# A change to a kernel

A Trainium2 kernel in raw Bass. Each change is traced through the code before it is run; then its result is given, and at the end why.

## The inputs

From the reference program:

~~~python
kernel_name = 'mk_flamingo_gated_d4_seqx_r8_634b9e'
~~~

The reference program's inputs, by name, type and shape:

~~~text
x: float32 [8, 128, 512]
ctx_4096: float32 [8, 128, 512]
pos_BxS2: int32 [8, 128]
mask_BxSxS2_ik0: int32 [8, 128, 128]
g_xattn: float32 [4]
g_ffn: float32 [4]
L0_xattn_Wq: float32 [1536, 512]
L0_xattn_Wk: float32 [384, 512]
L0_xattn_Wv: float32 [384, 512]
L0_xattn_Wo: float32 [512, 1536]
L0_ffn_W_base: float32 [512, 512]
L0_ffn_gate_W: float32 [8, 512]
L0_ffn_A: float32 [8, 8, 512]
L0_ffn_B: float32 [8, 512, 8]
L1_ffn_W_base: float32 [512, 512]
L1_ffn_b_base: float32 [512]
L1_ffn_enc0: float32 [32, 512]
L1_ffn_enc1: float32 [8, 512]
L1_ffn_coefs0: float32 [3, 512, 32]
L1_ffn_coefs1: float32 [3, 512, 8]
L1_ffn_mask0: bool [3, 512, 32]
L1_ffn_mask1: bool [3, 512, 8]
L2_xattn_Wq: float32 [512, 4096]
L2_xattn_Wk: float32 [512, 1024]
L2_xattn_Wv: float32 [512, 1024]
L2_xattn_Wo: float32 [4096, 512]
L2_ffn_W_base: float32 [512, 512]
L2_ffn_b_base: float32 [512]
L2_ffn_W_router: float32 [8, 512]
L2_ffn_lora_A: float32 [8, 16, 512]
L2_ffn_lora_B: float32 [8, 512, 16]
L3_xattn_Wq: float32 [4096, 512]
L3_xattn_Wk: float32 [1024, 512]
L3_xattn_Wv: float32 [1024, 512]
L3_xattn_Wd: float32 [512, 4096]
L3_ffn_W_base: float32 [512, 512]
L3_ffn_b_base: float32 [512]
L3_ffn_W_gate: float32 [8, 512]
L3_ffn_W_thr: float32 [512]
L3_ffn_b_thr: float32 [1]
L3_ffn_A_w: float32 [8, 16, 512]
L3_ffn_B_w: float32 [8, 512, 16]
~~~

## The kernel

This version passes the check below. Parts that the changes do not touch are left out, as marked.

~~~python
from contextlib import ExitStack
import numpy as np
import concourse.bass as bass
from concourse import mybir
from concourse.alu_op_type import AluOpType as ALU
F32 = mybir.dt.float32
F32R = mybir.dt.float32r
I32 = mybir.dt.int32
U8 = mybir.dt.uint8
ACT = mybir.ActivationFunctionType
X_AXIS = mybir.AxisListType.X
B, P, D = 8, 128, 512
T = B * P
# ... lines 14 to 19 stand in the diff
LN_EPS = 1e-5
FILL_ROPE = {3: [("K", 0), ("Q", 0)], 4: [("Q", 1), ("W", 0)], 5: [("V", 0), ("Q", 2)], 6: [("Q", 3)]}
# ... lines 22 to 25 left out
FF_START = {0: 5, 1: 0, 2: 5, 3: 5}
FF_NEXT = {1: "A2", 2: "A3"}
PROLOGUE, NOW, BEFORE = range(3)
class Layer:
    def __init__(self, name, groups, hd, sources, rope, gate):
        self.name, self.groups, self.hd, self.sources, self.rope, self.gate = name, groups, hd, sources, rope, gate
# ... lines 32 to 34 left out
        self.scale = float(hd) ** -0.5
        self.keys = sources * P
        self.weight_tiles = 10 * groups
        self.first = {b: sum(len(self.fill[k]) for k in range(3, b)) for b in range(3, 9)}
# ... lines 39 to 50 left out
        base = self.kinds(want, b, when != NOW) + inside
        return base if when == PROLOGUE else self.kinds_group(want) * g + base
    def tile(self, g, b, k, when=NOW):
        base = (self.off[b] if when == NOW else self.first[b]) + k
# ... lines 55 to 69 left out
def build(nc, inp, out):
    ctx = ExitStack()
    with ctx:
        sem = lambda name: ctx.enter_context(nc.semaphore(name))
# ... lines 74 to 78 left out
        def at(name, shape, dt, offset):
            return nc.alloc_sbuf_tensor_at(name, shape, dt, offset=offset)
        def new(name, shape, dt):
            size = int(np.prod(shape[1:])) * (1 if dt == U8 else 4)
            return at(name, shape, dt, region(size))
        x = new("x", [P, B, D], F32)
        r_xt = region(2 * 16384)
        xt_hi = at("xt_hi", [P, C, T], F32R, r_xt)
        xt_lo = at("xt_lo", [P, C, T], F32R, r_xt + 16384)
        ct_hi = new("ct_hi", [P, C, T], F32R)
        ct_lo = new("ct_lo", [P, C, T], F32R)
        r_wq, r_wkv, r_wo = region(16384), region(8192), region(16384)
        r_q, r_k, r_v, r_pt = region(32768), region(16384), region(12288), region(10240)
        raw = new("raw", [P, RAW, RAW_COLS], F32)
        probs = new("probs", [P, GH * 2 * P], F32)
        ot_hi = new("ot_hi", [P, GH * P], F32R)
        ot_lo = new("ot_lo", [P, GH * P], F32R)
        vt = new("vt", [P, HALF * P], F32)
        xn = new("xn", [P, 2, D], F32)
        bias = new("bias", [P, D], F32)
        consts = new("consts", [P, 2 * P + NE + C], F32)
        ident, blk = consts[:, 0:P], consts[:, P:2 * P]
        iota8, pidx = consts[:, 2 * P:2 * P + NE], consts[:, 2 * P + NE:]
        kc = new("kc", [P, B, 16], F32)
        gates = new("gates", [P, 8], F32)
        tg = new("tg", [P, 8], F32)
        stats = new("stats", [P, 2, 6], F32)
        mv = new("mv", [P, 2, 2], F32)
        ve = new("ve", [P, 2], F32)
        rstd = new("rstd", [P, 2], F32)
        minus_half = new("minus_half", [P, 1], F32)
        fill = new("fill", [P, 2], F32)
        negmax = new("negmax", [P, 2, GH], F32)
# ... lines 112 to 118 stand in the diff
        Lq = [Layer("L0", 4, 96, 2, False, 0), Layer("L2", 8, 128, 1, True, 4), Layer("L3", 8, 128, 1, True, 6)]
        for L in Lq:
# ... lines 121 to 125 left out
            L.wkv_hi = at(f"wkv_hi{n}", [P, 2, C, hd], F32R, r_wkv)
            L.wkv_lo = at(f"wkv_lo{n}", [P, 2, C, hd], F32R, r_wkv + 4096)
            L.wo_hi = at(f"wo_hi{n}", [P, GH, D], F32R, r_wo)
            L.wo_lo = at(f"wo_lo{n}", [P, GH, D], F32R, r_wo + 8192)
            L.q_hi = at(f"q_hi{n}", [P, GH, T], F32R, r_q)
            L.q_lo = at(f"q_lo{n}", [P, GH, T], F32R, r_q + 16384)
# ... lines 132 to 146 left out
        wt_hi = at("wt_hi", [P, C, D], F32R, r_wq)
        wt_lo = at("wt_lo", [P, C, D], F32R, r_wq + 8192)
        FF = []
        for f, er, extra in ((0, 64, 0), (1, 0, 0), (2, 128, 0), (3, 128, 2)):
# ... lines 151 to 163 stand in the diff
        kt_lo = at("kt_lo", [P, 2, C, P], F32R, r_pt + 4096)
        kvm = at("kvm", [P, P], F32, r_pt + 8192)
# ... lines 166 to 172 left out
        sel = at("sel", [P, B, B * 8], F32R, r_wkv)
        spread = at("spread", [B * 8, B, P], F32R, r_wkv + 2048)
# ... lines 175 to 189 left out
        ps = ctx.enter_context(nc.psum_tensor("ps", [P, 8, 512], F32))
        S_BANK, T_BANK, O_BANK, Y_BANK = 2, 4, 6, 7
        for L in Lq:
# ... lines 193 to 197 left out
            L.s_w = sem(f"{L.name}_w")
# ... lines 199 to 218 left out
        w_done = sem("w_done")
# ... lines 220 to 222 left out
        g_in, g_tanh = sem("g_in"), sem("g_tanh")
        ln_var, ln_rstd, ln_xn = sem("ln_var"), sem("ln_rstd"), sem("ln_xn")
# ... lines 225 to 231 stand in the diff
        cn_in = [sem(f"cn_in{j}") for j in range(2)]
        k_nmax, k_exp, k_t, k_head, k_done = (sem("k_nmax"), sem("k_exp"), sem("k_t"),
# ... lines 234 to 246 left out
        for phase, tiles in (("A0", Lq[0].weight_tiles), ("F0", 6), ("F1", C), ("A2", Lq[1].weight_tiles),
                             ("F2", 6), ("A3", Lq[2].weight_tiles), ("F3", 6)):
            order.append((phase, n, tiles))
            n += tiles
        W_BASE = {phase: first for phase, first, _ in order}
        LN = {"A0": 0, "F0": 8, "A1": 16, "F1": 24, "A2": 32, "F2": 40, "A3": 48, "F3": 56}
# ... lines 253 to 258 stand in the diff
            return s, n
# ... lines 260 to 263 left out
        def triple(pe, dst, l_hi, l_lo, r_hi, r_lo, start, stop):
            pe.matmul(dst, l_hi, r_hi, start=start, stop=False)
            pe.matmul(dst, l_hi, r_lo, start=False, stop=False)
            return pe.matmul(dst, l_lo, r_hi, start=False, stop=stop)
        block = ctx.enter_context(nc.Block())
        @block.sync
        def _(sp):
            def load_tile(base, n_static, per_loop, i, src, cols, parts=P):
                k = base + n_static
                if k >= RAW:
                    sp.wait_ge(w_done, k - RAW + 1 + per_loop * i)
                sp.dma_start(raw[0:parts, k % RAW, 0:cols], src).then_inc(raw_in[k % RAW], 16)
            def attention(L):
                base, wp, wo = W_BASE["A" + L.name[1]], inp[L.name + "_proj"], inp[L.name + "_out"]
                for t in range(6):
                    if L.name == "L0" and t == RAW:
                        for b in range(B):
                            sp.dma_start(cn_raw[:, b], inp["ctx"][b]).then_inc(cn_in[b // 4], 16)
                    load_tile(base, t, 0, 0, wp[0, t], C * L.hd)
                def group(i, last):
                    for h in range(GH):
                        load_tile(base, 6 + h, 10, i, wo[bass.ts(i, 1), h][0] if not isinstance(i, int) else wo[i, h],
                                  D, L.hd)
                    if not last:
                        for t in range(6):
                            load_tile(base, 10 + t, 10, i,
# ... lines 290 to 294 left out
            def feed_forward(f):
                base = W_BASE[f"F{f}"]
                if f >= 1:
# ... lines 298 to 307 stand in the diff
                sp.dma_start(x[:, b, :], inp["x"][b]).then_inc(x_in[b // 2], 16)
            sp.dma_start(gates[:], inp["gates"].broadcast_to([P, 8])).then_inc(g_in, 16)
            sp.dma_start(bthr[:], inp["b_thr"].broadcast_to([P, 1])).then_inc(g_in, 16)
            for c in range(C):
                sp.dma_start(ct_raw[:, c, :], inp["ctx_t"][c]).then_inc(ct_in, 16)
# ... lines 313 to 316 left out
            sp.dma_start(tab_raw[:], inp["rope2"]).then_inc(tab_in, 16)
            sp.dma_start(pos_i[:], inp["pos"].broadcast_to([P, T])).then_inc(pos_in, 16)
            sp.dma_start(four[:], inp["fourier"]).then_inc(four_in, 16)
            sp.dma_start(cf_in[:], inp["F1_coef"]).then_inc(four_in, 16)
            sp.dma_start(cm_in[:], inp["F1_mask"]).then_inc(four_in, 16)
            sp.dma_start(enc[:], inp["F1_enc"]).then_inc(four_in, 16)
            sp.dma_start(sel_in[:], inp["sel"]).then_inc(sel_dma, 16)
            sp.dma_start(spread_in[:], inp["spread"]).then_inc(sel_dma, 16)
            feed_forward(1)
            sp.wait_ge(oh_mm, C)
            sp.dma_start(mask_in[:], inp["mask"]).then_inc(m_in, 16)
            sp.dma_start(causal[:], inp["causal"]).then_inc(m_in, 16)
# ... lines 329 to 331 left out
            sp.dma_start(rot3[:], inp["rope3"]).then_inc(rot3_in, 16)
# ... lines 333 to 339 left out
        def _(pe):
            def norm_transpose(phase, b):
                n = LNT[phase] + b
                pe.wait_ge(ln_xn, LN[phase] + b + 1)
                if n >= 2:
                    pe.wait_ge(ln_done, n - 1)
                for c in range(C):
                    mm = pe.transpose(ps[:, b % 2, c * P:(c + 1) * P], xn[:, b % 2, c * P:(c + 1) * P], ident)
                mm.then_inc(ln_t, 1)
            def attention(L, phase):
                base, hd, after = W_BASE[phase], L.hd, "F" + phase[1]
# ... lines 351 to 406 left out
                def heads_out(b, i):
# ... lines 408 to 410 left out
                    for s in range(L.sources):
                        mm = triple(pe, ps[0:hd, O_BANK, :], L.v_hi[:, b, s], L.v_lo[:, b, s],
                                    L.pt_hi[:, s], L.pt_lo[:, s], s == 0, s == L.sources - 1)
                    mm.then_inc(L.s_o, 1)
                def out_proj(b, i):
# ... lines 416 to 419 left out
                    for h in range(GH):
                        mm = triple(pe, ps[:, Y_BANK, :], ot_hi[0:hd, h * P:(h + 1) * P],
# ... lines 422 to 460 left out
                group(L.groups - 1, True)
# ... lines 462 to 479 stand in the diff
                        mm = triple(pe, ps[:, 4 + b % 4, :], xt_hi[:, c, rows], xt_lo[:, c, rows],
# ... lines 481 to 497 stand in the diff
                        norm_transpose(FF_NEXT[f], s - 11)
            def l1_keys(s):
                if s <= B:
                    if s < B:
# ... lines 502 to 505 left out
                        for c in range(C):
                            mm = pe.transpose(ps[:, 2 + b % 2, c * P:(c + 1) * P],
                                              probs[:, b % 2 * D + c * P:b % 2 * D + (c + 1) * P], ident)
                        mm.then_inc(k_t, 1)
                    if s >= 1:
# ... lines 511 to 514 left out
                        for c in range(C):
                            mm = triple(pe, ps[:, 4 + b % 2, 0:P], kt_hi[:, b % 2, c], kt_lo[:, b % 2, c],
                                        ct_hi[:, c, b * P:(b + 1) * P], ct_lo[:, c, b * P:(b + 1) * P],
                                        c == 0, c == C - 1)
                        mm.then_inc(k_kv, 1)
            def l1_denominators():
                pe.wait_ge(sel_done, 1)
                for b in range(B):
                    pe.wait_ge(a_done, b + 1)
                    pe.matmul(ps[0:B * 8, 2, :], sel[:, b], e_hi[:, b], start=b == 0, stop=False)
                    mm = pe.matmul(ps[0:B * 8, 2, :], sel[:, b], e_lo[:, b], start=False, stop=b == B - 1)
# ... lines 526 to 540 left out
            def rope_tables():
                pe.wait_ge(tab_done, 1)
                for c in range(C):
                    pe.wait_ge(oh, c + 1)
                    for t in range(2):
                        for half in range(2):
                            bank, tok = 4 + 2 * t + half, slice(half * 512, (half + 1) * 512)
# ... lines 548 to 588 left out
        def _(v):
            links = [0]
            def link(ins):
                links[0] += 1
                ins.then_inc(chain, 1)
                v.wait_ge(chain, links[0])
            def norm_stats(phase, b):
                n = LN[phase] + b
                link(v.bn_stats(stats[:, b % 2], x[:, b]))
                link(v.bn_aggr(mv[:, b % 2], stats[:, b % 2]))
                if n >= 2:
                    v.wait_ge(ln_rstd, n - 1)
                v.tensor_scalar(ve[:, b % 2:b % 2 + 1], mv[:, b % 2, 1:2], LN_EPS, None, ALU.add).then_inc(ln_var, 1)
            def norm_rows(phase, b):
                n = LN[phase] + b
                v.wait_ge(ln_rstd, n + 1)
                if phase != "A1" and b >= 2:
                    v.wait_ge(ln_t, LNT[phase] + b - 1)
                if phase == "A1" and b >= 2:
                    v.wait_ge(a_exp, b - 1)
                v.tensor_scalar(xn[:, b % 2], x[:, b], mv[:, b % 2, 0:1], rstd[:, b % 2:b % 2 + 1],
                                ALU.subtract, ALU.mult).then_inc(ln_xn, 1)
            def norm_tail(phase, b):
                n = LNT[phase] + b
                v.wait_ge(ln_head, n + 1)
                cols = slice(b * P, (b + 1) * P)
                v.tensor_tensor(xt_lo[:, :, cols], ps[:, b % 2, :].rearrange("p (c t) -> p c t", c=C),
                                xt_hi[:, :, cols], ALU.subtract).then_inc(ln_done, 1)
            def norm_step(phase, s):
                if 0 <= s < B:
                    norm_stats(phase, s)
                if 1 <= s <= B:
                    norm_rows(phase, s - 1)
                if 2 <= s < B + 2:
                    norm_tail(phase, s - 2)
            def attention(L, phase):
# ... lines 625 to 692 left out
                def residual(b, i):
                    v.wait_ge(L.s_y, B * i + b + 1)
                    v.scalar_tensor_tensor(out=x[:, b], in0=ps[:, Y_BANK, :], scalar=tg[:, L.gate:L.gate + 1],
                                           in1=x[:, b], op0=ALU.mult, op1=ALU.add).then_inc(L.s_x, 1)
                def group(i, last):
# ... lines 698 to 727 left out
                    residual(B - 1, i)
# ... lines 729 to 736 left out
                with v.Fori(0, L.groups - 1) as i:
# ... lines 738 to 825 stand in the diff
                    if s < B:
                        v.wait_ge(cn_in[s // 4], 64)
                        v.tensor_reduce(negmax[:, s % 2, s // 2:s // 2 + 1], cn_raw[:, s], X_AXIS, ALU.max,
                                        negate=True).then_inc(k_nmax, 1)
                    if 1 <= s <= B:
                        b = s - 1
                        v.wait_ge(k_head, b + 1)
                        v.tensor_tensor(kt_lo[:, b % 2], ps[:, 2 + b % 2, :].rearrange("p (c k) -> p c k", c=C),
                                        kt_hi[:, b % 2], ALU.subtract).then_inc(k_done, 1)
                    if s >= 2:
# ... lines 836 to 840 left out
                        v.tensor_reduce(kc[:, b], kvm[:].rearrange("p (g e) -> p e g", e=16), X_AXIS,
                                        ALU.add).then_inc(k_sum, 1)
            def l1_attention():
                for s in range(B + 2):
# ... lines 845 to 848 left out
                    if s >= 2:
                        b = s - 2
                        v.wait_ge(a_head, b + 1)
                        v.tensor_tensor(e_lo[:, b], probs[:, b % 2 * D:(b % 2 + 1) * D], e_hi[:, b],
                                        ALU.subtract).then_inc(a_done, 1)
# ... lines 854 to 878 left out
            for c in range(C):
                v.wait_ge(ct_head, c + 1)
                v.tensor_tensor(ct_lo[:, c], ct_raw[:, c], ct_hi[:, c], ALU.subtract).then_inc(ct_done, 1)
# ... lines 882 to 890 left out
            v.tensor_scalar(mask3[:, 0], causal[:], 0.0, None, ALU.is_equal).then_inc(m_done, 1)
# ... lines 892 to 898 left out
        def _(act):
            def norm_head(phase, b):
                n = LNT[phase] + b
                act.wait_ge(ln_t, n + 1)
                act.copy(xt_hi[:, :, b * P:(b + 1) * P],
                         ps[:, b % 2, :].rearrange("p (c t) -> p c t", c=C)).then_inc(ln_head, 1)
# ... lines 905 to 910 stand in the diff
                    dst = {0: L.wq_hi[:, 0], 1: L.wkv_hi[:, 0], 2: L.wq_hi[:, 1], 3: L.wkv_hi[:, 1],
                           4: L.wq_hi[:, 2], 5: L.wq_hi[:, 3]}[t]
                    weight_head(base, n_static, per_loop, i, dst.rearrange("p c d -> p (c d)"), C * hd)
                def head(b, k, i, when=NOW):
                    kind, n = L.fill[b][k]
                    half = L.half[b]
                    t, bank = L.tile(i, b, k, when)
                    m, a = L.index("KQ", i, b, k, when), L.index("KQ", 0, b, k, when) % 2
                    if kind == "W":
                        act.wait_ge(L.s_proj, t + 1)
                        act.copy(vt[0:hd], ps[0:hd, bank, :]).then_inc(L.s_w, 1)
# ... lines 922 to 940 left out
                def exps(b, i):
                    bank = S_BANK + (b % 2 if L.sources == 1 else 0)
                    act.wait_ge(L.s_nb, B * i + b + 1)
                    for h in range(GH):
                        at_ = h * L.keys
                        e = act.activation(probs[:, at_:at_ + L.keys],
                                           ps[:, bank + at_ // 512, at_ % 512:at_ % 512 + L.keys], ACT.Exp,
                                           bias=nbias[:, b % 2, h:h + 1], scale=L.scale,
                                           accum_out=sums[:, b % 2, h:h + 1])
                    e.then_inc(L.s_e, 1)
# ... lines 951 to 953 left out
                def o_head(b, i):
                    act.wait_ge(L.s_o, B * i + b + 1)
                    act.copy(ot_hi[0:hd], ps[0:hd, O_BANK, :]).then_inc(L.s_o_head, 1)
                def group(i, last):
                    for b in range(B):
# ... lines 959 to 975 left out
                        if b == 0:
                            act.wait_ge(L.s_x, B * i + 1)
                            for h in range(GH):
                                weight_head(base, 6 + h, 10, i, L.wo_hi[0:hd, h], D, hd)
                        elif not last:
                            for t in SPLIT_AT.get(b, []):
                                proj_weight(t, i, 10 + t, 10)
# ... lines 983 to 989 stand in the diff
                    o_head(B - 1, i)
# ... lines 991 to 1007 left out
                group(L.groups - 1, True)
# ... lines 1009 to 1035 stand in the diff
                if s <= B:
                    if s < B:
# ... lines 1038 to 1040 left out
                        act.activation(probs[:, s % 2 * D:(s % 2 + 1) * D], cn_raw[:, s], ACT.Exp,
                                       bias=negmax[:, s % 2, s // 2:s // 2 + 1],
                                       accum_out=sums[:, s % 2, s // 2:s // 2 + 1]).then_inc(k_exp, 1)
# ... lines 1044 to 1050 left out
            def l1_attention():
                act.wait_ge(tab_in, 16)
                act.copy(tab_hi[:], tab_raw[:]).then_inc(tab_head, 1)
                act.wait_ge(sel_dma, 32)
                act.copy(sel[:], sel_in[:]).then_inc(sel_done, 1)
                act.copy(spread[:], spread_in[:]).then_inc(sel_done, 1)
                for b in range(B):
# ... lines 1058 to 1060 left out
                    act.activation(probs[:, b % 2 * D:(b % 2 + 1) * D], xn[:, b % 2], ACT.Exp).then_inc(a_exp, 1)
                    act.wait_ge(a_exp, b + 1)
                    act.copy(e_hi[:, b], probs[:, b % 2 * D:(b % 2 + 1) * D]).then_inc(a_head, 1)
# ... lines 1064 to 1085 left out
            for c in range(C):
                act.copy(ct_hi[:, c], ct_raw[:, c]).then_inc(ct_head, 1)
# ... lines 1088 to 1100 left out
        def _(gp):
# ... lines 1102 to 1107 left out
                                 ALU.pow).then_inc(ln_rstd, 1)
            def weight_tail(base, n_static, per_loop, i, lo, hi, cols, parts=P):
# ... lines 1110 to 1115 stand in the diff
                    lo, hi = {0: (L.wq_lo[:, 0], L.wq_hi[:, 0]), 1: (L.wkv_lo[:, 0], L.wkv_hi[:, 0]),
                              2: (L.wq_lo[:, 1], L.wq_hi[:, 1]), 3: (L.wkv_lo[:, 1], L.wkv_hi[:, 1]),
                              4: (L.wq_lo[:, 2], L.wq_hi[:, 2]), 5: (L.wq_lo[:, 3], L.wq_hi[:, 3])}[t]
                    weight_tail(base, n_static, per_loop, i, lo.rearrange("p c d -> p (c d)"),
                                hi.rearrange("p c d -> p (c d)"), C * hd)
                def wo_tail(h, i):
                    weight_tail(base, 6 + h, 10, i, L.wo_lo[0:hd, h], L.wo_hi[0:hd, h], D, hd)
                def rotated(b, k, i, when):
                    return L.index("KQ", i, b, k, when), L.index("KQ", 0, b, k, when) % 2
                def add_up(b, k, i, when=NOW):
                    m, a = rotated(b, k, i, when)
                    gp.wait_ge(L.s_rope, m + 1)
                    gp.tensor_tensor(rope_a[:, a], rope_a[:, a], rope_b[:], ALU.add).then_inc(L.s_rsum, 1)
                def tail(b, k, i, when=NOW):
# ... lines 1130 to 1138 left out
                    gp.tensor_tensor(lo, rope_a[:, a], hi, ALU.subtract).then_inc(L.s_qk, 1)
                def normalise(b, i):
                    gp.wait_ge(L.s_rs, B * i + b + 1)
                    pv = probs[:, 0:GH * L.keys].rearrange("p (h k) -> p h k", h=GH)
                    gp.tensor_tensor(pv, pv, rsums[:, b % 2].unsqueeze(2).to_broadcast([P, GH, L.keys]),
                                     ALU.mult).then_inc(L.s_p, 1)
                def group(i, last):
                    for b in range(B):
# ... lines 1147 to 1168 left out
                                wo_tail(h, i)
                        elif not last:
# ... lines 1171 to 1177 stand in the diff
                    proj_weight(t, 0, t, 0)
# ... lines 1179 to 1187 left out
            def ff_weights(f):
                F, base = FF[f], W_BASE[f"F{f}"]
                if f == 1:
# ... lines 1191 to 1198 stand in the diff
                for b in range(min(FF_START[f], B), B):
                    norm_rstd(phase, b)
                    if f >= 1 and b >= 1:
                        for earlier in (range(b) if b == FF_START[f] else (b - 1,)):
# ... lines 1203 to 1205 left out
                if f in FF_NEXT:
                    for b in range(B):
                        norm_rstd(FF_NEXT[f], b)
            def add_bias(f, b):
                if b == 0:
                    gp.wait_ge(b_tg, FB[f] + 1)
                gp.wait_ge(ln_xn, LN[f"F{f}"] + b + 1)
                gp.tensor_tensor(x[:, b], x[:, b], bias[:], ALU.add).then_inc(b_x, 1)
            def own(ins):
                links[0] += 1
                ins.then_inc(pchain, 1)
                gp.wait_ge(pchain, links[0])
            links = [0]
            def l1_preparations():
# ... lines 1220 to 1232 left out
                for b in range(B):
                    ins = gp.tensor_tensor(kvs[:, b].rearrange("p (g e) -> p g e", e=16),
# ... lines 1235 to 1320 left out
        cols = [a[la].reshape(-1, D).T, a[lg].T]
# ... lines 1322 to 1325 left out
    rows = lambda w: w.reshape(3, C, P, -1).transpose(2, 1, 0, 3)
# ... lines 1327 to 1339 left out
~~~

## The check

Each version is built for the chip and then run in the instruction-level simulator with its race detector on. The run must end, and the outputs must be finite and agree with the reference within bounds. A version can fail by a data race, a semaphore race, a deadlock, NaN or inf, wrong values, a read of memory that it has not written, or a refusal by the build. The simulator fills memory that was never written with NaN and refuses most reads of bytes that still belong to an earlier tile.

## Change 1, to the kernel above

~~~diff
--- before.py
+++ after.py
@@ -14,6 +14,7 @@
 C = D // P
 HALF = 4
 GH = 4
+QUAD = 4
 NE = 8
 RAW = 5
 RAW_COLS = C * (P + NE + 2)
@@ -112,7 +113,8 @@
         nbias = new("nbias", [P, 2, GH], F32)
         sums = new("sums", [P, 2, GH], F32)
         rsums = new("rsums", [P, 2, GH], F32)
-        gt = new("gt", [P, 16, NE], F32)
+        gt = new("gt", [P, 16, QUAD, NE], F32)
+        gl = new("gl", [P, B, NE + 2], F32)
         thr = new("thr", [P, 8], F32)
         bthr = new("bthr", [P, 1], F32)
         assert cursor[0] <= nc.sbuf_usable_end
@@ -151,13 +153,11 @@
             n = er + NE + extra
             FF.append(dict(
                 f=f, er=er, cols=n,
-                ag_hi=at(f"ag_hi{f}", [P, C, n], F32R, r_q) if er else None,
-                ag_lo=at(f"ag_lo{f}", [P, C, n], F32R, r_q + 2304) if er else None,
+                ag_hi=at(f"ag_hi{f}", [P, C, n], F32R, r_wkv) if er else None,
+                ag_lo=at(f"ag_lo{f}", [P, C, n], F32R, r_wkv + 2304) if er else None,
                 lb_hi=at(f"lb_hi{f}", [P, D], F32R, r_q + 4608) if er else None,
                 lb_lo=at(f"lb_lo{f}", [P, D], F32R, r_q + 6656) if er else None))
-        hw = at("hw", [P, 2, P], F32, r_q + 8704)
-        hwt_hi = at("hwt_hi", [P, P], F32R, r_q + 9728)
-        hwt_lo = at("hwt_lo", [P, P], F32R, r_q + 10240)
+        hw = at("hw", [P, QUAD, P], F32, r_q + 8704)
         ct_raw = at("ct_raw", [P, C, T], F32, r_q + 16384)
         cn_raw = at("cn_raw", [P, B, D], F32, r_wo)
         kt_hi = at("kt_hi", [P, 2, C, P], F32R, r_pt)
@@ -225,7 +225,7 @@
         ln_t, ln_head, ln_done = sem("ln_t"), sem("ln_head"), sem("ln_done")
         chain = sem("chain")
         pchain = sem("pchain")
-        f_h, f_base, f_t, f_y = sem("f_h"), sem("f_base"), sem("f_t"), sem("f_y")
+        f_h, f_ev, f_t, f_y = sem("f_h"), sem("f_ev"), sem("f_t"), sem("f_y")
         f_nmax, f_exp, f_hw = sem("f_nmax"), sem("f_exp"), sem("f_hw")
         f_thead, f_tdone, f_x = sem("f_thead"), sem("f_tdone"), sem("f_x")
         b_in, b_tg, b_x = sem("b_in"), sem("b_tg"), sem("b_x")
@@ -253,6 +253,7 @@
         LNT = {"A0": 0, "F0": 8, "F1": 16, "A2": 24, "F2": 32, "A3": 40, "F3": 48}
         FN = {0: 0, 1: 8, 2: 16, 3: 24}
         FM = {0: 0, 2: 8, 3: 16}
+        FQ = {0: 0, 2: 2, 3: 4}
         FB = {1: 0, 2: 1, 3: 2}
         def slot(base, n_static, n):
             s = (base + n_static) % RAW
@@ -298,10 +299,13 @@
                     if f >= 2:
                         sp.wait_ge(b_x, B * (f - 1))
                     sp.dma_start(bias[:], inp[f"F{f}_bias"].broadcast_to([P, D])).then_inc(b_in, 16)
+                first = 0
+                if f != 1:
+                    load_tile(base, 0, 0, 0, inp[f"F{f}_ag"], C * FF[f]["cols"])
+                    first = 1
                 for c in range(C):
-                    load_tile(base, c, 0, 0, inp[f"F{f}_w"][c], D)
+                    load_tile(base, first + c, 0, 0, inp[f"F{f}_w"][c], D)
                 if f != 1:
-                    load_tile(base, C, 0, 0, inp[f"F{f}_ag"], C * FF[f]["cols"])
                     load_tile(base, C + 1, 0, 0, inp[f"F{f}_b"], D, FF[f]["er"])
             sp.dma_start(consts[:], inp["consts"]).then_inc(cst_in, 16)
             for b in range(B):
@@ -462,18 +466,22 @@
             def feed_forward(f):
                 F, base = FF[f], W_BASE[f"F{f}"]
                 er, phase = F["er"], f"F{f}"
+                def gates(b):
+                    rows = slice(b * P, (b + 1) * P)
+                    pe.wait_ge(ln_done, LNT[phase] + b + 1)
+                    if b == 0:
+                        pe.wait_ge(w_done, base + 1)
+                    if b >= 2:
+                        pe.wait_ge(f_ev, FM[f] + b - 1)
+                    for c in range(C):
+                        mm = triple(pe, ps[:, 2 + b % 2, 0:F["cols"]], xt_hi[:, c, rows], xt_lo[:, c, rows],
+                                    F["ag_hi"][:, c], F["ag_lo"][:, c], c == 0, c == C - 1)
+                    mm.then_inc(f_h, 1)
                 def products(b):
                     rows = slice(b * P, (b + 1) * P)
                     pe.wait_ge(ln_done, LNT[phase] + b + 1)
                     if b == 0:
-                        pe.wait_ge(w_done, base + (C + 2 if er else C))
-                    if er:
-                        if b >= 2:
-                            pe.wait_ge(f_tdone, FM[f] + b - 1)
-                        for c in range(C):
-                            mm = triple(pe, ps[:, 2 + b % 2, 0:F["cols"]], xt_hi[:, c, rows], xt_lo[:, c, rows],
-                                        F["ag_hi"][:, c], F["ag_lo"][:, c], c == 0, c == C - 1)
-                        mm.then_inc(f_h, 1)
+                        pe.wait_ge(w_done, base + (C + 1 if er else C))
                     if b >= 4:
                         pe.wait_ge(f_x, FN[f] + b - 3)
                     for c in range(C):
@@ -481,17 +489,41 @@
                                     wt_hi[:, c], wt_lo[:, c], c == 0, c == C - 1 and not er)
                     if not er:
                         mm.then_inc(f_y, 1)
+                def turn(q):
+                    pe.wait_ge(f_hw, FQ[f] + q + 1)
+                    pe.wait_ge(f_ev, FM[f] + B - 1)
+                    for j in range(QUAD):
+                        mm = pe.transpose(ps[0:er, 2, j * P:(j + 1) * P], hw[:, j, 0:er], ident)
+                    mm.then_inc(f_t, 1)
                 def experts(b):
-                    pe.wait_ge(f_hw, FM[f] + b + 1)
-                    pe.transpose(ps[0:er, 2 + b % 2, 256:384], hw[:, b % 2, 0:er], ident).then_inc(f_t, 1)
-                    pe.wait_ge(f_tdone, FM[f] + b + 1)
-                    triple(pe, ps[:, 4 + b % 4, :], hwt_hi[0:er], hwt_lo[0:er], F["lb_hi"][0:er], F["lb_lo"][0:er],
-                           False, True).then_inc(f_y, 1)
+                    j = slice(b % QUAD * P, (b % QUAD + 1) * P)
+                    if b % QUAD == 0:
+                        pe.wait_ge(f_tdone, FQ[f] + b // QUAD + 1)
+                    if b == 0:
+                        pe.wait_ge(w_done, base + C + 2)
+                    triple(pe, ps[:, 4 + b % 4, :], ot_hi[0:er, j], ot_lo[0:er, j], F["lb_hi"][0:er],
+                           F["lb_lo"][0:er], False, True).then_inc(f_y, 1)
+                if er:
+                    for b in range(QUAD):
+                        norm_transpose(phase, QUAD + b)
+                        gates(b)
+                    for b in range(QUAD, B):
+                        gates(b)
+                    for b in range(B + 3):
+                        if b < B:
+                            products(b)
+                        if b == 0:
+                            turn(0)
+                        if 1 <= b <= B:
+                            experts(b - 1)
+                        if b == QUAD:
+                            turn(1)
+                        if f in FF_NEXT and b >= 3:
+                            norm_transpose(FF_NEXT[f], b - 3)
+                    return
                 for s in range(FF_START[f], B + 12 if f in FF_NEXT else B + 7):
                     if 1 <= s <= B:
                         norm_transpose(phase, s - 1)
-                    if er and 7 <= s < B + 7:
-                        experts(s - 7)
                     if 5 <= s < B + 5:
                         products(s - 5)
                     if f in FF_NEXT and s >= 11 and s < B + 11:
@@ -738,88 +770,110 @@
                     group(i, False)
                 group(L.groups - 1, True)
                 v.wait_ge(L.s_x, B * L.groups + 1)
-            def top2_gate(f, b):
-                er, bank = FF[f]["er"], 2 + b % 2
-                m = FM[f] + b
-                logits = ps[:, bank, er:er + NE]
-                bc = lambda col: col.to_broadcast([P, NE])
+            spread8 = lambda col: col.unsqueeze(2).to_broadcast([P, QUAD, NE])
+            def logits(f, q):
+                v.wait_ge(f_ev, FM[f] + QUAD * (q + 1))
+                got = gl[:, q * QUAD:(q + 1) * QUAD, 0:NE]
+                link(v.tensor_reduce(gt[:, 1, :, 0], got, X_AXIS, ALU.max))
+                v.tensor_tensor(gt[:, 2], got, spread8(gt[:, 1, :, 0]), ALU.subtract).then_inc(f_nmax, 1)
+            def top2_gate(f, q, between):
+                e, iota = gt[:, 0], iota8.unsqueeze(1).to_broadcast([P, QUAD, NE])
+                logits(f, q)
+                v.wait_ge(f_exp, FQ[f] + q + 1)
+                link(v.tensor_reduce(gt[:, 1, :, 0], e, X_AXIS, ALU.max))
+                link(v.tensor_tensor(gt[:, 2], e, spread8(gt[:, 1, :, 0]), ALU.is_ge))
+                link(v.tensor_tensor(gt[:, 3], gt[:, 2], iota, ALU.mult))
+                link(v.tensor_reduce(gt[:, 4, :, 0], gt[:, 3], X_AXIS, ALU.max))
+                link(v.tensor_tensor(gt[:, 5], gt[:, 3], spread8(gt[:, 4, :, 0]), ALU.is_equal))
+                link(v.scalar_tensor_tensor(out=gt[:, 6], in0=gt[:, 5], scalar=-2.0, in1=e,
+                                            op0=ALU.mult, op1=ALU.add))
+                link(v.tensor_reduce(gt[:, 7, :, 0], gt[:, 6], X_AXIS, ALU.max))
+                link(v.tensor_tensor(gt[:, 8], gt[:, 6], spread8(gt[:, 7, :, 0]), ALU.is_ge))
+                link(v.tensor_tensor(gt[:, 9], gt[:, 8], iota, ALU.mult))
+                link(v.tensor_reduce(gt[:, 10, :, 0], gt[:, 9], X_AXIS, ALU.max))
+                between()
+                link(v.tensor_tensor(gt[:, 11], gt[:, 9], spread8(gt[:, 10, :, 0]), ALU.is_equal))
+                link(v.tensor_tensor(gt[:, 12], gt[:, 11], gt[:, 5], ALU.add))
+                link(v.tensor_tensor(gt[:, 13], gt[:, 12], e, ALU.mult))
+                link(v.tensor_reduce(gt[:, 14, :, 0], gt[:, 13], X_AXIS, ALU.add))
+                link(v.reciprocal(gt[:, 14, :, 1], gt[:, 14, :, 0]))
+                link(v.scalar_tensor_tensor(out=gt[:, 15], in0=gt[:, 13], scalar=2.0, in1=spread8(gt[:, 14, :, 1]),
+                                            op0=ALU.mult, op1=ALU.mult))
+                weigh(f, q)
+            def threshold_gate(f, q, between):
                 e = gt[:, 0]
-                v.wait_ge(f_h, m + 1)
-                v.tensor_reduce(thr[:, 0:1], logits, X_AXIS, ALU.max, negate=True).then_inc(f_nmax, 1)
-                v.wait_ge(f_exp, m + 1)
-                link(v.tensor_reduce(gt[:, 1, 0:1], e, X_AXIS, ALU.max))
-                link(v.scalar_tensor_tensor(out=gt[:, 2], in0=e, scalar=gt[:, 1, 0:1], in1=iota8,
-                                            op0=ALU.is_ge, op1=ALU.mult))
-                link(v.tensor_reduce(gt[:, 3, 0:1], gt[:, 2], X_AXIS, ALU.max))
-                link(v.tensor_scalar(gt[:, 4], gt[:, 2], gt[:, 3, 0:1], None, ALU.is_equal))
-                link(v.scalar_tensor_tensor(out=gt[:, 5], in0=gt[:, 4], scalar=-2.0, in1=e,
-                                            op0=ALU.mult, op1=ALU.add))
-                link(v.tensor_reduce(gt[:, 6, 0:1], gt[:, 5], X_AXIS, ALU.max))
-                link(v.scalar_tensor_tensor(out=gt[:, 7], in0=gt[:, 5], scalar=gt[:, 6, 0:1], in1=iota8,
-                                            op0=ALU.is_ge, op1=ALU.mult))
-                link(v.tensor_reduce(gt[:, 8, 0:1], gt[:, 7], X_AXIS, ALU.max))
-                link(v.scalar_tensor_tensor(out=gt[:, 9], in0=gt[:, 7], scalar=gt[:, 8, 0:1], in1=gt[:, 4],
-                                            op0=ALU.is_equal, op1=ALU.add))
-                link(v.tensor_tensor(gt[:, 10], gt[:, 9], e, ALU.mult))
-                link(v.tensor_reduce(gt[:, 11, 0:1], gt[:, 10], X_AXIS, ALU.add))
-                link(v.reciprocal(gt[:, 12, 0:1], gt[:, 11, 0:1]))
-                link(v.tensor_scalar(gt[:, 13], gt[:, 10], gt[:, 12, 0:1], 2.0, ALU.mult, ALU.mult))
-                weigh(f, b)
-            def threshold_gate(f, b):
-                er, bank = FF[f]["er"], 2 + b % 2
-                m = FM[f] + b
-                v.wait_ge(f_h, m + 1)
-                v.tensor_reduce(thr[:, 0:1], ps[:, bank, er:er + NE], X_AXIS, ALU.max, negate=True).then_inc(f_nmax, 1)
-                v.wait_ge(f_exp, m + 1)
-                v.reciprocal(gt[:, 1, 0:1], thr[:, 1:2])
-                link(v.tensor_scalar(gt[:, 2, 0:1], thr[:, 2:3], 1.0, None, ALU.add))
-                link(v.reciprocal(gt[:, 3, 0:1], gt[:, 2, 0:1]))
-                link(v.tensor_scalar(gt[:, 4, 0:1], gt[:, 3, 0:1], 0.125, None, ALU.mult))
-                link(v.tensor_scalar(gt[:, 5], gt[:, 0], gt[:, 1, 0:1], gt[:, 4, 0:1], ALU.mult, ALU.subtract))
-                link(v.tensor_scalar(gt[:, 6], gt[:, 5], 0.0, None, ALU.max))
-                link(v.tensor_reduce(gt[:, 7, 0:1], gt[:, 6], X_AXIS, ALU.add))
-                link(v.scalar_tensor_tensor(out=gt[:, 8, 0:1], in0=gt[:, 7, 0:1], scalar=0.0, in1=gt[:, 7, 0:1],
-                                            op0=ALU.is_equal, op1=ALU.add))
-                link(v.reciprocal(gt[:, 9, 0:1], gt[:, 8, 0:1]))
-                link(v.tensor_scalar(gt[:, 13], gt[:, 6], gt[:, 9, 0:1], 2.0, ALU.mult, ALU.mult))
-                weigh(f, b)
-            def weigh(f, b):
-                er, bank, m = FF[f]["er"], 2 + b % 2, FM[f] + b
-                if m >= 2:
-                    v.wait_ge(f_t, m - 1)
-                v.tensor_tensor(hw[:, b % 2, 0:er].rearrange("p (e r) -> p e r", e=NE),
-                                ps[:, bank, 0:er].rearrange("p (e r) -> p e r", e=NE),
-                                gt[:, 13].unsqueeze(2).to_broadcast([P, NE, er // NE]), ALU.mult).then_inc(f_hw, 1)
+                logits(f, q)
+                v.wait_ge(f_exp, FQ[f] + q + 1)
+                v.tensor_scalar(gt[:, 3, :, 0], gt[:, 14, :, 0], 1.0, None, ALU.add)
+                link(v.tensor_reduce(gt[:, 1, :, 0], e, X_AXIS, ALU.add))
+                v.reciprocal(gt[:, 4, :, 0], gt[:, 1, :, 0])
+                link(v.reciprocal(gt[:, 5, :, 0], gt[:, 3, :, 0]))
+                link(v.tensor_scalar(gt[:, 6, :, 0], gt[:, 5, :, 0], 0.125, None, ALU.mult))
+                link(v.tensor_tensor(gt[:, 7], e, spread8(gt[:, 4, :, 0]), ALU.mult))
+                link(v.tensor_tensor(gt[:, 8], gt[:, 7], spread8(gt[:, 6, :, 0]), ALU.subtract))
+                between()
+                link(v.tensor_scalar(gt[:, 9], gt[:, 8], 0.0, None, ALU.max))
+                link(v.tensor_reduce(gt[:, 10, :, 0], gt[:, 9], X_AXIS, ALU.add))
+                link(v.scalar_tensor_tensor(out=gt[:, 11, :, 0], in0=gt[:, 10, :, 0], scalar=0.0,
+                                            in1=gt[:, 10, :, 0], op0=ALU.is_equal, op1=ALU.add))
+                link(v.reciprocal(gt[:, 12, :, 0], gt[:, 11, :, 0]))
+                link(v.scalar_tensor_tensor(out=gt[:, 15], in0=gt[:, 9], scalar=2.0, in1=spread8(gt[:, 12, :, 0]),
+                                            op0=ALU.mult, op1=ALU.mult))
+                weigh(f, q)
+            def weigh(f, q):
+                er = FF[f]["er"]
+                if FQ[f] + q >= 1:
+                    v.wait_ge(f_t, FQ[f] + q)
+                h = probs[:, q * QUAD * P:(q + 1) * QUAD * P].rearrange("p (j t) -> p j t", j=QUAD)
+                for j in range(QUAD):
+                    wide = gt[:, 15, j].unsqueeze(2).to_broadcast([P, NE, er // NE])
+                    ins = v.tensor_tensor(hw[:, j, 0:er].rearrange("p (e r) -> p e r", e=NE),
+                                          h[:, j, 0:er].rearrange("p (e r) -> p e r", e=NE), wide, ALU.mult)
+                ins.then_inc(f_hw, 1)
             def feed_forward(f):
                 F, phase, gate = FF[f], f"F{f}", 2 * f + 1
                 er = F["er"]
                 if f >= 1:
                     v.wait_ge(b_in, 16 * (FB[f] + 1))
                     v.tensor_scalar(bias[:], bias[:], tg[:, gate:gate + 1], None, ALU.mult).then_inc(b_tg, 1)
+                def residual(b):
+                    v.wait_ge(f_y, FN[f] + b + 1)
+                    if f >= 1:
+                        v.wait_ge(b_x, FB[f] * B + b + 1)
+                    v.scalar_tensor_tensor(out=x[:, b], in0=ps[:, 4 + b % 4, :], scalar=tg[:, gate:gate + 1],
+                                           in1=x[:, b], op0=ALU.mult, op1=ALU.add).then_inc(f_x, 1)
+                def turned(q):
+                    v.wait_ge(f_thead, FQ[f] + q + 1)
+                    v.tensor_tensor(ot_lo[0:er], ps[0:er, 2, :], ot_hi[0:er], ALU.subtract).then_inc(f_tdone, 1)
+                def next_norm(s):
+                    if 0 <= s < B:
+                        v.wait_ge(f_x, FN[f] + s + 1)
+                        norm_stats(FF_NEXT[f], s)
+                    if 1 <= s <= B:
+                        norm_rows(FF_NEXT[f], s - 1)
+                    if 3 <= s <= B + 2:
+                        norm_tail(FF_NEXT[f], s - 3)
+                if er:
+                    for s in range(FF_START[f], B + 2):
+                        norm_step(phase, s)
+                    gate_of = threshold_gate if f == 3 else top2_gate
+                    gate_of(f, 0, lambda: None)
+                    gate_of(f, 1, lambda: turned(0))
+                    for b in range(B + 3):
+                        if b < B:
+                            residual(b)
+                        if b == QUAD - 1:
+                            turned(1)
+                        if f in FF_NEXT:
+                            next_norm(b)
+                    v.wait_ge(f_x, FN[f] + B)
+                    return
                 for s in range(FF_START[f], B + 12 if f in FF_NEXT else B + 8):
                     norm_step(phase, s)
-                    if er and 6 <= s < B + 6:
-                        (threshold_gate if f == 3 else top2_gate)(f, s - 6)
-                    if er and 7 <= s < B + 7:
-                        b = s - 7
-                        v.wait_ge(f_thead, FM[f] + b + 1)
-                        v.tensor_tensor(hwt_lo[0:er], ps[0:er, 2 + b % 2, 256:384], hwt_hi[0:er],
-                                        ALU.subtract).then_inc(f_tdone, 1)
                     if 8 <= s < B + 8:
-                        b = s - 8
-                        v.wait_ge(f_y, FN[f] + b + 1)
-                        if f >= 1:
-                            v.wait_ge(b_x, FB[f] * B + b + 1)
-                        v.scalar_tensor_tensor(out=x[:, b], in0=ps[:, 4 + b % 4, :], scalar=tg[:, gate:gate + 1],
-                                               in1=x[:, b], op0=ALU.mult, op1=ALU.add).then_inc(f_x, 1)
+                        residual(s - 8)
                     if f in FF_NEXT and s >= 9:
-                        if s - 9 < B:
-                            v.wait_ge(f_x, FN[f] + s - 8)
-                            norm_stats(FF_NEXT[f], s - 9)
-                        if 0 <= s - 10 < B:
-                            norm_rows(FF_NEXT[f], s - 10)
-                        if 0 <= s - 12 < B:
-                            norm_tail(FF_NEXT[f], s - 12)
+                        next_norm(s - 9)
                 v.wait_ge(f_x, FN[f] + B)
             def l1_keys(s):
                 if s <= B + 1:
@@ -905,6 +959,9 @@
             def weight_head(base, n_static, per_loop, i, dst, cols, parts=P):
                 s = raw_ready(act, base, n_static, per_loop, i)
                 act.copy(dst, raw[0:parts, s, 0:cols]).then_inc(w_head, 1)
+            def gate_weight(f):
+                F = FF[f]
+                weight_head(W_BASE[f"F{f}"], 0, 0, 0, F["ag_hi"][:].rearrange("p c n -> p (c n)"), C * F["cols"])
             def attention(L, phase):
                 base, hd, after = W_BASE[phase], L.hd, "F" + phase[1]
                 def proj_weight(t, i, n_static, per_loop):
@@ -983,7 +1040,8 @@
                         if last and b >= 4:
                             if b == 4:
                                 act.wait_ge(L.s_proj, L.tiles)
-                            weight_head(W_BASE[after], b - 4, 0, 0, wt_hi[:, b - 4], D)
+                                gate_weight(int(phase[1]))
+                            weight_head(W_BASE[after], b - 3, 0, 0, wt_hi[:, b - 4], D)
                         if last and b >= 5:
                             norm_head(after, b - 5)
                     pt_head(B - 1, i)
@@ -1009,27 +1067,47 @@
             def ff_weights(f):
                 F, base = FF[f], W_BASE[f"F{f}"]
                 if F["er"]:
-                    weight_head(base, C, 0, 0, F["ag_hi"][:].rearrange("p c n -> p (c n)"), C * F["cols"])
                     weight_head(base, C + 1, 0, 0, F["lb_hi"][0:F["er"]], D, F["er"])
             def feed_forward(f):
                 F, phase = FF[f], f"F{f}"
                 er = F["er"]
+                def taken(b):
+                    act.wait_ge(f_h, FM[f] + b + 1)
+                    act.copy(probs[:, b * P:b * P + er], ps[:, 2 + b % 2, 0:er])
+                    act.copy(gl[:, b, 0:F["cols"] - er], ps[:, 2 + b % 2, er:F["cols"]]).then_inc(f_ev, 1)
+                def exps(q):
+                    act.wait_ge(f_nmax, FQ[f] + q + 1)
+                    e = act.activation(gt[:, 0], gt[:, 2], ACT.Exp)
+                    if f == 3:
+                        e = act.activation(gt[:, 14, :, 0], gl[:, q * QUAD:(q + 1) * QUAD, NE], ACT.Exp,
+                                           bias=thr[:, 3:4], scale=-1.0)
+                    e.then_inc(f_exp, 1)
+                def turned(q):
+                    act.wait_ge(f_t, FQ[f] + q + 1)
+                    act.copy(ot_hi[0:er], ps[0:er, 2, :]).then_inc(f_thead, 1)
+                if er:
+                    norm_head(phase, QUAD - 1)
+                    for b in range(QUAD):
+                        norm_head(phase, QUAD + b)
+                        taken(b)
+                    taken(QUAD)
+                    exps(0)
+                    for b in range(QUAD + 1, B):
+                        taken(b)
+                    exps(1)
+                    turned(0)
+                    for b in range(B):
+                        if f in FF_NEXT and b >= 2:
+                            norm_head(FF_NEXT[f], b - 2)
+                        if b == QUAD - 1:
+                            turned(1)
+                    if f in FF_NEXT:
+                        for b in range(B - 2, B):
+                            norm_head(FF_NEXT[f], b)
+                    return
                 for s in range(FF_START[f], B + 12 if f in FF_NEXT else B + 8):
                     if 2 <= s < B + 2:
                         norm_head(phase, s - 2)
-                    if er and 6 <= s < B + 6:
-                        b = s - 6
-                        act.wait_ge(f_nmax, FM[f] + b + 1)
-                        e = act.activation(gt[:, 0], ps[:, 2 + b % 2, er:er + NE], ACT.Exp, bias=thr[:, 0:1],
-                                           accum_out=thr[:, 1:2])
-                        if f == 3:
-                            e = act.activation(thr[:, 2:3], ps[:, 2 + b % 2, er + NE:er + NE + 1], ACT.Exp,
-                                               bias=thr[:, 3:4], scale=-1.0)
-                        e.then_inc(f_exp, 1)
-                    if er and 7 <= s < B + 7:
-                        b = s - 7
-                        act.wait_ge(f_t, FM[f] + b + 1)
-                        act.copy(hwt_hi[0:er], ps[0:er, 2 + b % 2, 256:384]).then_inc(f_thead, 1)
                     if f in FF_NEXT and 12 <= s:
                         norm_head(FF_NEXT[f], s - 12)
             def l1_keys(s):
@@ -1110,6 +1188,10 @@
                 k = base + n_static
                 gp.wait_ge(w_head, k + 1 + per_loop * i)
                 gp.tensor_tensor(lo, raw[0:parts, k % RAW, 0:cols], hi, ALU.subtract).then_inc(w_done, 1)
+            def gate_weight(f):
+                F = FF[f]
+                weight_tail(W_BASE[f"F{f}"], 0, 0, 0, F["ag_lo"][:].rearrange("p c n -> p (c n)"),
+                            F["ag_hi"][:].rearrange("p c n -> p (c n)"), C * F["cols"])
             def attention(L, phase):
                 base, hd, after = W_BASE[phase], L.hd, "F" + phase[1]
                 def proj_weight(t, i, n_static, per_loop):
@@ -1171,7 +1253,9 @@
                             for t in SPLIT_AT.get(b, []):
                                 proj_weight(t, i, 10 + t, 10)
                         if last and b >= 4:
-                            weight_tail(W_BASE[after], b - 4, 0, 0, wt_lo[:, b - 4], wt_hi[:, b - 4], D)
+                            if b == 4:
+                                gate_weight(int(phase[1]))
+                            weight_tail(W_BASE[after], b - 3, 0, 0, wt_lo[:, b - 4], wt_hi[:, b - 4], D)
                         if last and b >= 3:
                             norm_rstd(after, b - 3)
                 for t in range(6):
@@ -1191,8 +1275,6 @@
                     for c in range(C):
                         weight_tail(base, c, 0, 0, wt_lo[:, c], wt_hi[:, c], D)
                 if F["er"]:
-                    weight_tail(base, C, 0, 0, F["ag_lo"][:].rearrange("p c n -> p (c n)"),
-                                F["ag_hi"][:].rearrange("p c n -> p (c n)"), C * F["cols"])
                     weight_tail(base, C + 1, 0, 0, F["lb_lo"][0:F["er"]], F["lb_hi"][0:F["er"]], D, F["er"])
             def feed_forward(f):
                 phase = f"F{f}"
~~~

### Trace

1. Hunks in order.
- `QUAD = 4` is added.
- `gt` grows to [P,16,4,8]; `gl` [P,8,10] is new.
- `ag_hi/ag_lo` move from `r_q` to `r_wkv`. `hw` becomes four rows deep and `hwt_*` go.
- `f_base` is replaced by `f_ev`; `FQ` counts quads.
- SP loads the gate tile at index 0, the four w tiles at 1..4 and the b tile at 5.
- PE gets `gates`, `turn` and a new `experts`, using banks 2, 3 and 4..7 and reading `ot_hi/ot_lo`.
- DVE gates work on four rows at once. `residual`, `turned` and `next_norm` are factored out.
- ACT gets `gate_weight`, `taken`, `exps` and `turned`. Pool gets `gate_weight`.

2. Space, in bytes per partition.
- x, xt and ct: 16384+32768+32768 = 81920.
- wq, wkv and wo: 40960, giving 122880.
- q, k, v and pt: 71680, giving 194560.
- raw 5*552*4 = 11040, giving 205600. probs 4096, ot 4096, vt 2048, xn 4096 and bias 2048 give 221984.
- consts 1072, kc 512 and small tensors about 284 give 223852.
- gt 2048, gl 320, thr 32 and bthr 4 give 226256, before any rounding.

The old total was 224400. The Trainium skill's SBUF page puts active memory at 229376, which leaves 3120. It also names a 16 KiB scratch, but the passing total already exceeds 212992, so that reserve is not taken in full here. The exact `sbuf_usable_end` and the rounding in `region` are left out. A small doubt remains.

3. Overlays. `ag_hi` is at most 4*138*4 = 2208, under 2304, and `ag_lo` ends at 4512 of 8192. `hw` spans 8704..10752, where `hwt_lo` ended before, and `lb_lo` ends at 8704. Do projections still read `wkv` when the gate head is written? ACT does `act.wait_ge(L.s_proj, L.tiles)` just before `gate_weight`. Pool's tail follows `w_head`. Closed by that wait.

4. Weight indices. ACT writes 0, then `b - 3` = 1..4, then `C + 1` = 5, and Pool does the same. SP loads 0, 1..4, 5. PE waits for base+1 (gate), base+5 (products) and base+6 (experts), matching Pool's order. F1 keeps first=0 and waits base+4. Tile 5 waits for `w_done` base+1, which the gate tail gives during attention.

5. First half of an expert FF.
- PE issues transpose 4, gates 0, transpose 5, gates 1, transpose 6, gates 2 (f_ev 1), transpose 7, gates 3 (f_ev 2), then gates 4..7 (f_ev 3..6).
- ACT issues head 3, head 4, taken 0, head 5, taken 1, head 6, taken 2, head 7, taken 3, taken 4, exps 0, taken 5..7, exps 1, turned 0.
- DVE runs s=5..9: tail 3 needs head 3, tail 4 needs head 4, and so on. Transpose 6 needs tail 4, and transpose 7 needs tail 5. Each is produced earlier, so no cycle forms.
- `exps(0)` needs `f_nmax`, whose `logits(0)` needs f_ev 4. This is met by taken 3.

6. Does `taken` overwrite live `probs`? It waits for `f_h`. PE matmuls complete in program order, so the attention's transposes of `probs` are finished. Width is 8*128 = 1024 columns, and row 7 ends at 896+128. `f_ev` sits on the second ACT copy, and ACT is strict FIFO. The copies into `gl` cover 8 columns, or 10 for f=3; column NE is read only when f=3.

7. `gt` hazards. ACT reads `gt[:, 2]` and writes `gt[:, 0]` only after `f_nmax`. DVE rewrites `gt[:, 2]` only after `f_exp`. For quad 1, `f_nmax` comes after every linked read of `gt[:, 0]` in quad 0. In the threshold gate, slot 3 is written unlinked, but the next linked reduce completes behind it before slot 3 is read. Slot 4 is likewise followed by the linked slot 5. Slot 14 from ACT is read after `f_exp`.

8. Arithmetic. Top-2: max, is_ge, times iota, max, is_equal gives the first winner. Minus 2 and a repeat gives the second. The sum times e, divided by its sum and times 2, equals the old form. Threshold: e/sum − 0.125/(1+exp(−z+b)), clamped, with the zero-sum guard, times 2. Logits minus max before Exp replaces the bias. The shapes [P,4,8] with `unsqueeze(2)` and `unsqueeze(1)` broadcasts agree. The Vector operands now lie in SBUF, with no second PSUM input.

9. Turning. `turn(0)` writes bank 2 after f_ev ≥ FM+7, so taken 6, the last reader of bank 2, is done; taken 7 reads bank 3. `turn(1)` is behind `experts(0)`, which waited for `f_tdone` FQ+1, so both readers of bank 2 are done. Does ACT's second `ot_hi` copy hit experts 0..3? PE reaches `turn(1)` at b=4 after `experts(3)`, and `f_t` follows it. `hw` for quad 1 waits for `f_t` FQ+1. `turned(0)` runs in `between`, before that wait.

10. Second half for f=2, the tightest ordering.
- DVE b=0..2: residuals 0..2, stats 0..2, rows 0 and 1.
- DVE b=3: residual 3 needs experts 3 (PE b=4). PE b=4 opens with products 4, needing f_x FN+1, which residual 0 gave.
- PE b=3 ran transpose 0 (rows 0). PE b=4 ends with `turn(1)` and transpose 1 (rows 1).
- ACT: head 0, head 1, then `turned(1)`. DVE `turned(1)` then frees experts 4 at PE b=5.
- Transpose 2 needs rows 2 and tail 0, both in DVE b=3 after `turned(1)`.
- Last: PE b=10 is transpose 7, with rows 7 at DVE b=8 and tail 5 at b=8. ACT heads 6 and 7 close it. No cycle.

11. Banks 4..7: products b starts the group, experts b continues it with start False, and products b+1 goes to another bank. Products 4 waits for residual 0. No bit clearing falls between them.

12. F1's path: `next_norm(s - 9)` gives stats s−9, rows s−10, tail s−12, as before.

13. After F0, ACT leaves at `turned(1)`, while PE may still run products 5..7 and experts 4..7. Its next writes are `tab_hi`, `sel` and `spread`. The latter two lie over `ag`, last read by gates 7, which taken 7 awaited. `tab_hi`'s address and the SP waits before `tab_raw` are left out. The `e_hi` and F1 work follow DVE's `f_x` wait through `ln_xn`. Any left-out wait on `f_t` or `f_tdone` with old counts, or a use of `f_base`, cannot be judged.

14. Weighing. No printed line gives a fault. The riskiest new access is the reuse of `ot_hi` for quad 1 while experts read quad 0. It is closed by `if b == QUAD: turn(1)`, placed after `experts(b - 1)`. Left-out placement after F0 and the few KiB of space are the remaining risks. The forecast is a pass.

Verdict before the run: it passes the check (chance of passing: 80 in 100).

### Result

The version passed the check. It also gave the right result on a Trainium2 chip.

## Why change 1 passed

A near version failed with a data race:

~~~text
PsumBankConflict: PSUM bank conflict (core 0): PE WRITE(ps) and the earlier Activation READ(ps) both use PSUM bank 2, partitions 0-31, and nothing orders them: the earlier instruction is Activation instruction #371 and engine PE is only synchronized with Activation instructions through #369.
Prior Instruction I-8369 : ACT TensorCopy out=[dt.float32@gl_76_set+60:[[80, 128], [1, 8]]] in=[dt.float32@ps_set+1088:[[4096, 128], [1, 8]]]  update:S[f_ev]++1
[cut]
~~~

From that version to this one:

~~~diff
--- before.py
+++ after.py
@@ -492,4 +492,5 @@
                 def turn(q):
                     pe.wait_ge(f_hw, FQ[f] + q + 1)
+                    pe.wait_ge(f_ev, FM[f] + B - 1)
                     for j in range(QUAD):
                         mm = pe.transpose(ps[0:er, 2, j * P:(j + 1) * P], hw[:, j, 0:er], ident)
~~~

The easiest place to break is bank 2. ACT's `taken` reads it for rows 0, 2, 4 and 6, and `turn` then overwrites it.

The wait `pe.wait_ge(f_hw, FQ[f] + q + 1)` does not cover row 6. Quad 0's `f_hw` rests on `logits(f, 0)`, which needs only `f_ev` FM+4, and on `exps(0)`, which ACT issues before rows 5 to 7. PE's strongest other wait is in `gates(7)`: `pe.wait_ge(f_ev, FM[f] + b - 1)` gives FM+6, through row 5.

The near version lacked `pe.wait_ge(f_ev, FM[f] + B - 1)`. Its message names an ACT read of `ps_set+1088`, which is bank 2 at column 64 (er = 64, so F0), written to `gl` offset 60, row 6 at 10 per row. It is instruction #371, with PE ordered only through #369, likely row 5's last copy. The added wait asks for FM+7, and row 6's second copy supplies that increment. Row 7 reads bank 3.

For `turn(1)`, `experts(0)` has already waited for `f_tdone`, so both readers of the first turned block are finished.

The PSUM page states the rule: two engines on one bank and 32-partition quadrant must be ordered, whatever the columns. The message applies it.

The trace in hindsight. The forecast was right. Step 9 decided it: it took `turn(0)` to `f_ev` FM+7, row 6 as the last reader of bank 2, and row 7 as bank 3, which is exactly the pair in the near version's message. Step 14 instead ranked the `ot_hi` reuse as riskiest. Steps 2 and 13 left doubts resting on unprinted lines: the usable end and `region` rounding, and what follows F0, including old counts on `f_t` or any use of `f_base`. The build and the pass settle these for the checker, and the correct chip run shows no harm there.

To carry over. When work is batched and a PSUM bank is reused for the batch result, check that the writer waits for the last evacuation of that bank; a wait on the first batch's result may cover only the earlier rows.
